# A change to a kernel

A Trainium2 kernel in raw Bass. Each change is traced through the code before it is run; then its result is given, and at the end why.

## The inputs

From the reference program:

~~~python
kernel_name = 'mk_flamingo_gated_d2_seqx_r8_b06e83'
~~~

The reference program's inputs, by name, type and shape:

~~~text
x: float32 [8, 256, 128]
ctx_1024: float32 [8, 512, 128]
g_xattn: float32 [2]
g_ffn: float32 [2]
L0_xattn_Wq: float32 [128, 128]
L0_xattn_bq: float32 [128]
L0_xattn_Wk: float32 [128, 128]
L0_xattn_bk: float32 [128]
L0_xattn_Wv: float32 [128, 128]
L0_xattn_bv: float32 [128]
L0_xattn_Wo: float32 [128, 128]
L0_xattn_bo: float32 [128]
L0_ffn_gate_w: float32 [8, 128]
L0_ffn_gate_b: float32 [8]
L0_ffn_w1: float32 [8, 512, 128]
L0_ffn_b1: float32 [8, 512]
L0_ffn_w2: float32 [8, 128, 512]
L0_ffn_b2: float32 [8, 128]
L1_xattn_sa_wq: float32 [128, 128]
L1_xattn_sa_bq: float32 [128]
L1_xattn_sa_wk: float32 [128, 128]
L1_xattn_sa_bk: float32 [128]
L1_xattn_sa_wv: float32 [128, 128]
L1_xattn_sa_bv: float32 [128]
L1_xattn_ln1_g: float32 [128]
L1_xattn_ln1_b: float32 [128]
L1_xattn_ca_wq: float32 [128, 128]
L1_xattn_ca_bq: float32 [128]
L1_xattn_ca_wk: float32 [128, 128]
L1_xattn_ca_bk: float32 [128]
L1_xattn_ca_wv: float32 [128, 128]
L1_xattn_ca_bv: float32 [128]
L1_xattn_ln2_g: float32 [128]
L1_xattn_ln2_b: float32 [128]
L1_xattn_fc1_w: float32 [128, 512]
L1_xattn_fc1_b: float32 [512]
L1_xattn_fc2_w: float32 [512, 128]
L1_xattn_fc2_b: float32 [128]
L1_xattn_ln3_g: float32 [128]
L1_xattn_ln3_b: float32 [128]
L1_ffn_g1: float32 [128]
L1_ffn_g2: float32 [128]
L1_ffn_wq: float32 [128, 128]
L1_ffn_wk: float32 [128, 32]
L1_ffn_wv: float32 [128, 32]
L1_ffn_wo: float32 [128, 128]
L1_ffn_gate: float32 [128, 4]
L1_ffn_w1: float32 [4, 128, 384]
L1_ffn_w2: float32 [4, 384, 128]
L1_ffn_w3: float32 [4, 128, 384]
~~~

## The kernel

This version passes the check below. Parts that the changes do not touch are left out, as marked.

~~~python
from contextlib import ExitStack
import numpy as np
import concourse.bass as bass
import concourse.mybir as mybir
from concourse.alu_op_type import AluOpType as ALU
F32 = mybir.dt.float32
BF16 = mybir.dt.bfloat16
ACT = mybir.ActivationFunctionType
AX = mybir.AxisListType
P = 128
D = 128
B = 8
SQ = 256
QT = SQ // P
SC = 512
HEADS = 16
HD = D // HEADS
PARTS = 3
ROWS = PARTS * PARTS * HD
MROW = 96
KROWS = MROW + PARTS
GH = 4
NG = HEADS // GH
VW = 32
SCALE = float(HD) ** -0.5
RING = 8
M0 = 1
TWO_ONES = float(np.array(0x3F803F80, np.uint32).view(np.float32))
LQ, LR, LI = 1, 4, 12
BIG = -1.0e30
E0, H0 = 8, 512
E1, H1 = 4, 384
HF = 512
BLK = 512
NBLK = B * SQ // BLK
BT = BLK // P
EPS = 1e-5
EPS_RMS = 1.1920928955078125e-07
class Lin:
    def __init__(self, k, m=0):
        self.k, self.m = k, m
    def __add__(self, o):
        return Lin(self.k + o.k, self.m + o.m) if isinstance(o, Lin) else Lin(self.k + o, self.m)
    def __sub__(self, o):
        return self + (-o)
    def __mul__(self, c):
        return Lin(self.k * c, self.m * c)
    def half(self):
        return Lin(self.k // 2, self.m // 2)
    def odd(self):
        return self.k % 2
    def on(self, j):
        return self.k if j is None or self.m == 0 else j * self.m + self.k
class Att:
    def __init__(self, n, name, keys, own_kv, rope, wo, tail):
        self.n, self.name, self.keys, self.own_kv, self.rope, self.wo, self.tail = n, name, keys, own_kv, rope, wo, tail
        self.kt = keys // P
        self.slots = HEADS * self.kt * SQ // 1024
        self.hps = HEADS // self.slots
        self.gs = self.slots // NG
        self.lead = 2 * self.gs + self.gs // 2
ATTS = [
# ... lines 63 to 69 left out
def att_steps(a, misc0, split_post):
# ... lines 71 to 73 left out
    def number(steps, iters):
        uses = sum(s[3] for s in steps)
        out = []
        for kind, b, arg, use in steps:
            out.append((kind, b, arg, Lin(count[0], uses if iters else 0) if use else None))
            count[0] += use
        if iters:
            count[0] += uses * (iters - 1)
        segs.append((iters, out))
    def s_units(b, s, out, u):
        out.append(("S", b, (s, u), 0))
        if u == 1 and s % gs == gs - 1:
            out.append(("maxsplit", b, s // gs, 0))
    def project(b):
        return [("q", b, None, 1), ("k", b, None, 1)]
    def output(b):
        it = {6: [("ctx", b, 0, 1)], 7: [("ctx", b, 1, 1)], 15: [("nT", b, None, 1)]}
        if a.wo:
            it[8] = [("aT", b, None, 1)]
            it[11] = [("proj", b, None, 1)]
            it[14] = [("apply", b, None, 0)]
        else:
            it[8] = [("resid", b, None, 0)]
            it[12] = [("apply", b, None, 0)]
        return it
    def body(b, first, left):
        items = {p: [] for p in range(16)}
        def put(p, *steps):
            items[p] += list(steps)
        put(M0, ("maxT", b, 1, 1))
        if left >= 1:
            put(LQ, ("loadqk", b + 1, None, 0))
        if not first:
            put(LR, ("loadres", b - 1, None, 0))
        put(M0 + 4, ("maxT", b, 2, 1))
        put(M0 + 8, ("maxT", b, 3, 1))
        if left >= 1:
            put(M0 + 12, ("maxT", b + 1, 0, 1))
        if left >= 2:
            put(2, ("q", b + 2, None, 1), ("qsplit", b + 2, None, 0))
            put(4, ("k", b + 2, None, 1), ("ksplit", b + 2, 0, 0))
            put(5, ("qstore", b + 2, None, 0))
            if a.kt > 2:
                put(9, ("ksplit", b + 2, 1, 0))
            put(10 if a.kt == 2 else 14, ("kstore", b + 2, None, 0))
        if not first:
            for p, st in output(b - 1).items():
                put(p, *st)
        if left >= 1:
            put(10, ("v", b + 1, None, 1))
        if left >= 3:
            put(LI, ("loadin", b + 3, None, 0))
        out = []
        for s in range(sl):
            out.append(("E", b, s, 0))
            t = s + a.lead
            lead = (b, t) if t < sl else (b + 1, t - sl)
            has = t < sl or left >= 1
            if has:
                s_units(*lead, out, 0)
            per = 16 // sl
            out += items[per * s]
            if s >= gs or not first:
                out.append(("AV", b if s >= gs else b - 1, ((s // gs - 1) % NG, s % gs), 0))
            if has:
                s_units(*lead, out, 1)
            if per == 2:
                out += items[per * s + 1]
        return out
    pre = [("loadin", Lin(b), None, 0) for b in range(2)]
    for b in range(2):
        pre += project(Lin(b)) + [("qsplit", Lin(b), None, 0), ("ksplit", Lin(b), 0, 0)]
        if a.kt > 2:
            pre.append(("ksplit", Lin(b), 1, 0))
        pre += [("qstore", Lin(b), None, 0), ("kstore", Lin(b), None, 0)]
        if b == 0:
            pre += [("loadqk", Lin(0), None, 0), ("v", Lin(0), None, 1), ("loadin", Lin(2), None, 0)]
            for s in range(a.lead):
                for u in range(2):
                    s_units(Lin(0), s, pre, u)
    pre.append(("maxT", Lin(0), 0, 1))
    number(pre, None)
    number(body(Lin(0), True, 7), None)
    iters = (B - 4) // 2
    number(body(Lin(1, 2), False, 3) + body(Lin(2, 2), False, 3), iters)
    for b in range(2 * iters + 1, B):
        number(body(Lin(b), False, B - 1 - b), None)
    last = Lin(B - 1)
    post = [st for p, sts in sorted(output(last).items()) for st in sts]
    tail = [("loadres", last, None, 0)] + [("AV", last, (NG - 1, p), 0) for p in range(gs)]
    number(tail if split_post else tail + post, None)
    return segs, post, count[0]
def program(nc, dram, outs):
    es = ExitStack()
    with es:
        def sb(name, shape, dt=F32):
            return es.enter_context(nc.sbuf_tensor(name, shape, dt))
        def sem(name):
            return es.enter_context(nc.semaphore(name))
        def scratch(name, shape, dt=F32):
            return nc.dram_tensor(name, shape, dt, kind="Internal").ap()
        T = B * SQ
# ... lines 176 to 180 left out
        RES = {"att0": ("x", "x1"), "att1": ("z", "y1"), "att2": ("y1", "y2"), "att3": ("z4", "u")}
        NEXT = {"att0": "moe0", "att1": "att2", "att2": "ffn", "att3": "moe1"}
        e_ps = es.enter_context(nc.psum_tensor("e_ps", [P, 2, 1024], F32))
        s_ps = es.enter_context(nc.psum_tensor("s_ps", [P, 2, 512], F32))
        av_ps = es.enter_context(nc.psum_tensor("av_ps", [P, 512], F32))
        misc = es.enter_context(nc.psum_tensor("misc", [P, 512], F32))
        hid_ps = e_ps[:, :, :].rearrange("p a (b c) -> p (a b) c", b=2)
        ident = sb("ident", [P, P])
        identb = sb("identb", [P, P], BF16)
        wts = sb("wts", [P, 16, D])
        WI = {n: i for i, n in enumerate(("att0_q", "att0_k", "att0_v", "att0_o", "att1_q", "att1_k", "att1_v",
# ... lines 192 to 194 left out
        VI = {n: i for i, n in enumerate(("att0_bo", "att0_bv", "att1_bv", "att2_bv", "att1_g", "att1_b",
                                          "att2_g", "att2_b", "ffn_g", "ffn_b", "g1", "att3_g"))}
        cols = sb("cols", [P, 8])
        CI = {n: i for i, n in enumerate(("att0_q", "att0_k", "att1_q", "att1_k", "att2_q", "att2_k", "fc2_b"))}
        qbias = sb("qbias", [P, 8])
        gates = sb("gates", [P, 4])
        tg = sb("tg", [P, 4])
        GI = {"att0": 0, "ffn": 1, "moe0": 2, "moe1": 3}
        ropes = sb("ropes", [P, 4, SQ])
        mask_f = sb("mask_f", [P, 3, P])
# ... lines 205 to 210 left out
        w1_0 = wbig[:, 0:E0 * H0].rearrange("p (e h) -> p e h", e=E0)
        w2_0 = wbig[:, E0 * H0:2 * E0 * H0].rearrange("p (e t d) -> p e t d", e=E0, t=H0 // P)
        w1_1 = wbig[:, 0:E1 * H1].rearrange("p (e h) -> p e h", e=E1)
        w3_1 = wbig[:, E1 * H1:2 * E1 * H1].rearrange("p (e h) -> p e h", e=E1)
        w2_1 = wbig[:, 2 * E1 * H1:3 * E1 * H1].rearrange("p (e t d) -> p e t d", e=E1, t=H1 // P)
        fc1 = wbig[:, 3 * E1 * H1:3 * E1 * H1 + HF]
        fc2 = wbig[:, 3 * E1 * H1 + HF:3 * E1 * H1 + 2 * HF].rearrange("p (t d) -> p t d", t=HF // P)
# ... lines 218 to 222 left out
        sel_f = sb("sel_f", [E0, E0, P])
# ... lines 224 to 230 left out
        OT = sb("OT", [P, 2, NG, SQ])
# ... lines 232 to 257 left out
        fres = OT[:, 0, :, :].rearrange("p a b -> p (a b)").rearrange("p (a t d) -> p a t d", a=2, t=BT)
        fres2 = OT[:, 1, :, :].rearrange("p a b -> p (a b)").rearrange("p (a t d) -> p a t d", a=2, t=BT)
        ft1, ft2, ft3 = (qk[:, SC * n:SC * n + SC].rearrange("p (t d) -> p t d", t=BT) for n in range(3))
# ... lines 261 to 273 left out
        weights_loaded = sem("weights_loaded")
# ... lines 275 to 299 left out
        fin_loaded = [sem("fin_loaded0"), sem("fin_loaded1")]
        f_loaded = [sem("f_loaded0"), sem("f_loaded1")]
        f_stats = sem("f_stats")
        f_rstd = sem("f_rstd")
        f_norm = sem("f_norm")
# ... lines 305 to 314 left out
        plan = []
# ... lines 316 to 318 left out
        hid_at = mask_at = ga_at = gate_at = yb_at = 0
        order = ["norm0", "att0", "moe0", "att1", "att2", "ffn", "att3", "moe1"]
        atts = {a.name: a for a in ATTS}
        for name in order:
# ... lines 323 to 325 left out
                ph["segs"], post, misc_at = att_steps(atts[name], misc_at, name in ("att0", "att2", "att3"))
                stored_at += 2 * 16 * B // 2
            else:
                if name != "norm0":
                    ph["before"], ph["post"] = plan[-1]["att"], post
                ph.update(fstat=fstat_at, fnorm=fnorm_at, fload=fload_at, fin=fin_at, hid=hid_at, mask=mask_at,
                          ga=ga_at, gate=gate_at, y=yb_at)
                misc_at += len(FF_ORDER[name])
                stored_at += 16 * NBLK // 2 * {"norm0": 1, "moe0": 3, "ffn": 3, "moe1": 1}[name]
                fload_at += 16 * NBLK // 2 * {"norm0": 1, "moe0": 1, "ffn": 2, "moe1": 2}[name]
                fin_at += 16 * NBLK // 2 * (name != "norm0")
                fstat_at += NBLK * {"norm0": 1, "moe0": 1, "ffn": 3, "moe1": 0}[name]
                fnorm_at += NBLK * {"norm0": 1, "moe0": 1, "ffn": 1, "moe1": 0}[name]
                hid_at += NBLK * {"norm0": 0, "moe0": E0 * 4, "ffn": 4, "moe1": E1 * 3}[name]
                ga_at += NBLK * {"norm0": 0, "moe0": E0 * 4, "ffn": 0, "moe1": E1 * 3}[name]
                mask_at += NBLK * {"norm0": 0, "moe0": E0, "ffn": 0, "moe1": E1}[name]
                gate_at += NBLK * {"norm0": 0, "moe0": 1, "ffn": 0, "moe1": 1}[name]
                yb_at += NBLK * (name != "norm0")
            plan.append(ph)
        FF = {
            "norm0": dict(misc=1, loads=1, stats=1, norm=1, stores=1),
            "moe0": dict(misc=4, loads=1, stats=1, norm=1, stores=3, experts=E0, tiles=4, lag=4),
            "ffn": dict(misc=2, loads=2, stats=3, norm=1, stores=3, experts=1, tiles=4, lag=4),
            "moe1": dict(misc=3, loads=2, stats=0, norm=0, stores=1, experts=E1, tiles=3, lag=3),
        }
        for f in FF.values():
            f["hid"] = f.get("experts", 0) * f.get("tiles", 0)
        CONSTS = 16 * 6
        WEIGHTS = 16 * (16 + 11)
        WEIGHTS2 = WEIGHTS + 16 * 5
        STORED0 = [next(p["stored"] for p in plan if p["name"] == a.name) for a in ATTS]
        V_USE = {}
        for ph in plan:
            if "att" in ph:
                for iters, steps in ph["segs"]:
                    for st in steps:
                        if st[0] == "v":
                            V_USE[(ph["name"], st[1].k, st[1].m)] = st[3]
        def v_made(a, b):
            if (a.name, b.k, b.m) in V_USE:
                return V_USE[(a.name, b.k, b.m)] + 1
            base = V_USE[(a.name, 2, 2)]
            return Lin(base.k + (b.k - 2) * (base.m // 2) + 1, base.m if b.m else 0)
        def post_misc(ph, k):
            key = (("post", k), 0)
            return Lin(ph["misc"] + FF_ORDER[ph["name"]].index(key)) if key in FF_ORDER[ph["name"]] else None
        def post_step(step_fn, ph, k):
            kind, b, arg, use = ph["post"][k]
            step_fn(ph["before"], kind, b, arg, post_misc(ph, k), None)
        def tail_misc(ph, i):
            return FF_ORDER[ph["name"]].index(("nT", i))
        block = es.enter_context(nc.Block())
        def batch_no(a, b):
            return b + B * a.n
        def group_no(a, b, g):
            return (b + B * a.n) * NG + g
        def slot_no(a, b, s):
            return b * a.slots + (SLOT0[a.n] + s)
        def in_count(a, b):
            per = 16 if a.own_kv else 32
            return b.half() * per + (IN0[a.n] + per)
        def value(eng, c, j):
            return c.on(j) if j is None or c.m == 0 else eng.snap(c.on(j))
        def run_att(eng, ph, step_fn):
            for iters, steps in ph["segs"]:
                if iters:
                    with eng.Fori(0, iters) as j:
                        for st in steps:
                            step_fn(ph["att"], st[0], st[1], st[2], st[3], j)
                else:
                    for st in steps:
                        step_fn(ph["att"], st[0], st[1], st[2], st[3], None)
        @block.sync
        def _(sp):
            n_const = [0]
            def const(dst, src):
                sp.dma_start(dst, src).then_inc(const_loaded, 16)
                n_const[0] += 1
            def weight(dst, src):
                sp.dma_start(dst, src).then_inc(weights_loaded, 16)
            const(ident[:, :], dram["ident"])
            const(mask_f[:, :, :], dram["masks"])
            const(gates[:, 0:2], dram["g_xattn"].partition_broadcast(P))
            const(gates[:, 2:4], dram["g_ffn"].partition_broadcast(P))
            const(cols[:, :], dram["cols"])
            const(sel_f[:, :, :], dram["sel"])
            assert n_const[0] * 16 == CONSTS
            count_regs = [sp.alloc_register(f"count{i}") for i in range(2)]
            def early(c, j, i):
                if j is None or c.m == 0:
                    return c.k
                sp.reg_mov(count_regs[i], c.on(j))
                return count_regs[i]
            def load_fin(name, i):
                sp.dma_start(fin[:, i % 2, :], feat[name][:, i * BLK:(i + 1) * BLK]).then_inc(fin_loaded[i % 2], 16)
            def load_block(ph, i):
                name, f = ph["name"], FF[ph["name"]]
                par = i % 2
                if i >= 2:
                    sp.wait_ge(out_stored[par], ph["stored"] + 16 * f["stores"] * (i // 2))
                if name != "norm0" and i >= 2:
                    load_fin(name, i)
                blk = slice(i * BLK, (i + 1) * BLK)
                for dst, src in {"norm0": [(fres, "x")], "moe0": [(fres, "x1")], "ffn": [(fres, "y2"), (fres2, "x2")],
                                 "moe1": [(fres, "u"), (fres2, "x3")]}[name]:
                    sp.dma_start(dst[:, par, :, :], rows[src][blk, :].rearrange("(t p) d -> p t d", p=P)) \
                        .then_inc(f_loaded[par], 16)
            def store_block(ph, i):
                name, f, par = ph["name"], FF[ph["name"]], i % 2
                blk = slice(i * BLK, (i + 1) * BLK)
                if f["norm"]:
                    sp.wait_ge(misc_drained, ph["misc"] + tail_misc(ph, i) + 1)
                    nxt = {"norm0": "att0", "moe0": "att1", "ffn": "att3"}[name]
                    sp.dma_start(feat[nxt][:, blk], fT[:, :]).then_inc(out_stored[par], 16)
                else:
                    sp.wait_ge(y_ready, ph["y"] + i + 1)
                    sp.wait_ge(f_norm, 3 * NBLK + i + 1)
                for src, dst in {"norm0": [], "moe0": [(ft1, "x2"), (ft2, "z")], "ffn": [(ft2, "x3"), (ft3, "z4")],
                                 "moe1": [(ft1, "out")]}[name]:
                    sp.dma_start(rows[dst][blk, :].rearrange("(t p) d -> p t d", p=P), src[:, :, :]) \
                        .then_inc(out_stored[par], 16)
            def att_step(a, kind, b, arg, m, j):
                n = batch_no(a, b)
                par = b.odd()
                if kind == "loadin":
                    at = value(sp, b, j)
                    if a.name == "att2" and b.m == 0 and b.k <= 3:
                        count = STORED0[1] + 32 * ((b.k // 2 + 1) if b.k < 3 else B // 2)
                        sp.wait_ge(out_stored[par], count)
                        if b.k == 3:
                            sp.wait_ge(out_stored[1 - par], count)
                    if b.m or b.k >= 2:
                        sp.wait_ge(misc_filled, v_made(a, b - 2).on(j))
                    src = feat[a.name].rearrange("p (b c) -> b p c", c=SQ)
                    sp.dma_start(inT[:, par, :], src[at]).then_inc(in_loaded[par], 16)
                    if not a.own_kv:
                        sp.dma_start(ctxT[:, par, :], dram["ctxT"][at]).then_inc(in_loaded[par], 16)
                elif kind == "qstore":
                    before = early(n.half() * 96, j, 0)
                    sp.wait_ge(q_split, (n + 1).on(j))
                    if n.m or n.k >= 2:
                        sp.wait_ge(qk_loaded[par], before)
                    sp.dma_start(q_scr[par].rearrange("t p c -> p t c"), qp[:, :, :]).then_inc(q_stored[par], 16)
                elif kind == "kstore":
                    sp.wait_ge(k_split, (n + 1).on(j))
                    dst = k_scr[par].rearrange("t p c -> p t c")[:, :, 0:a.keys]
                    sp.dma_start(dst[:, 0:3, :], kp[:, :, 0:a.keys]).then_inc(k_stored[par], 16)
                    sp.dma_start(dst[:, 3:5, :], kp[:, 0:2, 0:a.keys]).then_inc(k_stored[par], 16)
                elif kind == "loadqk":
                    stored_q = early((n.half() + 1) * 16, j, 0)
                    stored_k = early((n.half() + 1) * 32, j, 1)
                    if b.m or b.k >= 2:
                        used = value(sp, slot_no(a, b - 1, 0), j)
                        sp.wait_ge(e_filled, used)
                    if a.n == 0 and b.m == 0 and b.k == 0:
                        sp.wait_ge(operands_set, 1)
                    sp.wait_ge(q_stored[par], stored_q)
                    q_src = q_scr[par].rearrange("t (d h) c -> (t d) h c", h=HEADS)
                    k_src = k_scr[par].rearrange("t (d h) c -> (t d) h c", h=HEADS)
                    w = PARTS * HD
                    for r in range(PARTS):
                        sp.dma_start(Qst[w * r:w * r + w, par, :, :], q_src).then_inc(qk_loaded[par], 16)
                    sp.wait_ge(k_stored[par], stored_k)
                    for r in range(PARTS):
                        sp.dma_start(Kst[w * r:w * r + w, par, :, 0:a.keys],
                                     k_src[HD * r:HD * r + w, :, 0:a.keys]).then_inc(qk_loaded[par], 16)
                elif kind == "maxT":
                    sp.wait_ge(misc_drained, (m + 1).on(j))
                    sp.dma_start(Qst[MROW:MROW + PARTS, par, GH * arg:GH * arg + GH, :], mrow[:, arg % 2, :]) \
                        .then_inc(rows_landed[arg % 2], 16)
                elif kind == "loadres":
                    src = rows[RES[a.name][0]].rearrange("(b t p) d -> b p t d", p=P, t=QT)
                    sp.dma_start(res[:, par, :, :], src[b.on(j)]).then_inc(res_loaded[par], 16)
                elif kind == "nT":
                    at = value(sp, b, j)
                    sp.wait_ge(misc_drained, (m + 1).on(j))
                    dst = rows[RES[a.name][1]].rearrange("(b t p) d -> b p t d", p=P, t=QT)
                    own = newres if a.tail != "affine" else normed
                    sp.dma_start(dst[at], own[:, par, :, :]).then_inc(out_stored[par], 16)
                    dst = feat[NEXT[a.name]].rearrange("p (b c) -> b p c", c=SQ)
                    sp.dma_start(dst[at], nT[:, :]).then_inc(out_stored[par], 16)
            for ph in plan:
                if "post" in ph:
                    first = STORED0[ph["before"].n]
                    sp.wait_ge(out_stored[0], first + 64)
                    sp.wait_ge(out_stored[1], first + 64)
                    load_fin(ph["name"], 0)
                    load_fin(ph["name"], 1)
                    for k, st in enumerate(ph["post"]):
                        att_step(ph["before"], st[0], st[1], st[2], post_misc(ph, k), None)
                if ph["stored"] and not (ph["name"] == "att2"):
                    sp.wait_ge(out_stored[0], ph["stored"])
                    sp.wait_ge(out_stored[1], ph["stored"])
                if ph["name"] == "norm0":
                    load_block(ph, 0)
                    load_block(ph, 1)
                    for n, i in WI.items():
                        weight(wts[:, i, :], dram["wts"][i])
                    weight(vecs[:, :, :].rearrange("p a b -> p (a b)"),
                           dram["vecs"].rearrange("a b -> (a b)").partition_broadcast(P))
                    weight(ropes[:, :, :], dram["ropes"])
                    weight(gw0[:, :], dram["gw0"])
                    weight(gb0[:, :], dram["gb0"].partition_broadcast(P))
                    weight(iota[:, :], dram["iota"].partition_broadcast(P))
                    weight(b1_0[:, :, :], dram["b1_0"])
                    weight(b2_0[:, :], dram["b2_0"])
                    weight(w1_0[:, :, :], dram["w1_0"])
                    weight(w2_0[:, :, :, :], dram["w2_0"])
                    weight(fc1b[:, :], dram["fc1b"])
                    weight(gw1[:, :], dram["gw1"])
                    for i in range(NBLK):
                        store_block(ph, i)
                        if i + 2 < NBLK:
                            load_block(ph, i + 2)
                elif "att" in ph:
                    if ph["name"] == "att1":
                        weight(w1_1[:, :, :], dram["w1_1"])
                        weight(w3_1[:, :, :], dram["w3_1"])
                        weight(w2_1[:, :, :, :], dram["w2_1"])
                        weight(fc1[:, :], dram["fc1"])
                        weight(fc2[:, :, :], dram["fc2"])
                    run_att(sp, ph, att_step)
                else:
                    load_block(ph, 0)
                    load_block(ph, 1)
                    for i in range(NBLK):
                        store_block(ph, i)
                        if i + 2 < NBLK:
                            load_block(ph, i + 2)
            sp.wait_ge(out_stored[0], plan[-1]["stored"] + 16 * NBLK // 2)
            sp.wait_ge(out_stored[1], plan[-1]["stored"] + 16 * NBLK // 2)
        @block.gpsimd
        def _(po):
# ... lines 559 to 562 left out
            def ones_rows():
                po.drain()
                po.memset(Kst[MROW:P, :, :, :].bitcast(F32), TWO_ONES).then_inc(operands_set, 1)
            def split(src, parts, r, c0, c1, sem_in, count, j):
                po.drain()
                po.wait_ge(sem_in, count)
                po.tensor_tensor(r[:, c0:c1], src[:, c0:c1], parts[:, 0, c0:c1], ALU.subtract)
                po.drain()
                po.tensor_copy(parts[:, 1, c0:c1], r[:, c0:c1])
                po.drain()
                return po.tensor_tensor(parts[:, 2, c0:c1], r[:, c0:c1], parts[:, 1, c0:c1], ALU.subtract)
            def att_step(a, kind, b, arg, m, j):
                n = batch_no(a, b)
                if kind == "qsplit":
                    split(qf, qp, rq, 0, SQ, q_ready, (n + 1).on(j), j).then_inc(q_split, 1)
                elif kind == "ksplit":
                    last = split(kf, kp, rk, SQ * arg, SQ * arg + SQ, k_ready, (n + 1).on(j), j)
                    if arg == a.kt // 2 - 1:
                        last.then_inc(k_split, 1)
                elif kind == "maxsplit":
                    g = group_no(a, b, arg)
                    po.drain()
                    po.wait_ge(s_drained, (slot_no(a, b, (arg + 1) * a.gs) * 2).on(j))
                    if g.m or g.k >= 4:
                        po.wait_ge(rows_landed[arg % 2], (g.half() * 16 - 16).on(j))
                    src = nmax[:, arg, :, :]
                    r3 = mres[:, 0, :].rearrange("p (a b) -> p a b", a=QT)
                    r4 = mres[:, 1, :].rearrange("p (a b) -> p a b", a=QT)
                    dst = mparts[:, arg, :, :, :]
                    po.tensor_tensor(dst[:, :, 0, :], src, zero8, ALU.add)
                    po.drain()
                    po.tensor_tensor(r3, src, dst[:, :, 0, :], ALU.subtract)
                    po.drain()
                    po.tensor_copy(dst[:, :, 1, :], r3)
                    po.drain()
                    po.tensor_tensor(dst[:, :, 2, :], r3, dst[:, :, 1, :], ALU.subtract).then_inc(max_split, 1)
                elif kind in ("resid", "proj"):
                    po.drain()
                    po.wait_ge(stats_ready, (n + 1).on(j))
                    rsqrt(QT, 2 if a.tail == "rms" else 1).then_inc(rstd_ready, 1)
            def rsqrt(t, how):
                if how == 2:
                    po.tensor_tensor(rin[:, 0:t], mv[:, 0:t, 0], mv[:, 0:t, 0], ALU.mult)
                    po.drain()
                    po.tensor_tensor(rin[:, 0:t], rin[:, 0:t], mv[:, 0:t, 1], ALU.add)
                    po.drain()
                    po.tensor_tensor(rin[:, 0:t], rin[:, 0:t], epss[:, 1, 0:t], ALU.add)
                else:
                    po.tensor_tensor(rin[:, 0:t], mv[:, 0:t, 1], epss[:, 0, 0:t], ALU.add)
                po.drain()
                return po.tensor_tensor(rstd[:, 0:t], rin[:, 0:t], nhalf[:, 0:t], ALU.pow)
            for ph in plan:
                if "att" in ph:
                    run_att(po, ph, att_step)
                else:
# ... lines 618 to 620 left out
                    for i in range(NBLK):
                        for s in range(f["stats"]):
                            po.drain()
                            po.wait_ge(f_stats, ph["fstat"] + i * f["stats"] + s + 1)
                            rms = ph["name"] == "ffn" and s == 2
                            rsqrt(BT, 2 if rms else 1).then_inc(f_rstd, 1)
# ... lines 627 to 629 left out
        def _(act):
            act.wait_ge(const_loaded, CONSTS)
            act.activation(tg[:, :], gates[:, :], ACT.Tanh)
            act.activation(maskb[:, :, :], mask_f[:, :, :], ACT.Copy)
            act.activation(sel_b[:, :, :], sel_f[:, :, :], ACT.Copy)
            act.activation(identb[:, :], ident[:, :], ACT.Copy)
            act.activation(qbias[:, :], cols[:, :], ACT.Copy, scale=SCALE).then_inc(consts_made, 1)
            act.wait_ge(consts_made, 1)
            def att_step(a, kind, b, arg, m, j):
                n = batch_no(a, b)
                par = b.odd()
                if kind == "E":
                    c = slot_no(a, b, arg)
                    act.wait_ge(e_filled, (c + 1).on(j))
                    back = arg - RING
                    if b.m or b.k > 0 or back >= 0:
                        gb = group_no(a, b, 0) + back // a.gs
                        act.wait_ge(av_filled, (gb + 1).on(j))
                    act.activation(prob[:, arg % RING, :], e_ps[:, arg % 2, :], ACT.Exp).then_inc(probs_ready, 1)
                elif kind == "AV" and arg[1] == a.gs - 1:
                    act.wait_ge(av_filled, (group_no(a, b, arg[0]) + 1).on(j))
                    act.activation(OT[:, par, arg[0], :], av_ps[:, 0:SQ], ACT.Copy).then_inc(av_drained, 1)
                elif kind == "q" and not a.rope:
                    act.wait_ge(misc_filled, (m + 1).on(j))
                    if n.m or n.k >= 1:
                        act.wait_ge(q_stored[1 - par], ((n + 1).half() * 16).on(j))
                    c = CI[a.name + "_q"]
                    act.activation(qf[:, :], misc[:, 0:SQ], ACT.Identity, bias=qbias[:, c:c + 1], scale=SCALE)
                    act.activation(qp[:, 0, :], misc[:, 0:SQ], ACT.Identity, bias=qbias[:, c:c + 1], scale=SCALE) \
                        .then_inc(q_ready, 1)
                    act.wait_ge(q_ready, (n + 1).on(j))
                    act.sem_inc(misc_drained, 1)
                elif kind == "k" and not a.rope:
                    act.wait_ge(misc_filled, (m + 1).on(j))
                    if n.m or n.k >= 1:
                        act.wait_ge(k_stored[1 - par], ((n + 1).half() * 32).on(j))
                    c = CI[a.name + "_k"]
                    act.activation(kf[:, 0:a.keys], misc[:, 0:a.keys], ACT.Identity, bias=cols[:, c:c + 1])
                    act.activation(kp[:, 0, 0:a.keys], misc[:, 0:a.keys], ACT.Identity, bias=cols[:, c:c + 1]) \
                        .then_inc(k_ready, 1)
                    act.wait_ge(k_ready, (n + 1).on(j))
                    act.sem_inc(misc_drained, 1)
                elif kind == "maxT":
                    gn = group_no(a, b, arg)
                    act.wait_ge(misc_filled, (m + 1).on(j))
                    if gn.m or gn.k >= 2:
                        act.wait_ge(rows_landed[arg % 2], (gn.half() * 16).on(j))
                    act.activation(mrow[:, arg % 2, :], misc[0:PARTS * GH, :].bitcast(BF16)[:, 0:SQ], ACT.Copy) \
                        .then_inc(misc_drained, 1)
                elif kind == "aT":
                    act.wait_ge(misc_filled, (m + 1).on(j))
                    act.activation(aT[:, :], misc[:, 0:SQ], ACT.Copy).then_inc(misc_drained, 1)
                elif kind == "nT":
                    act.wait_ge(misc_filled, (m + 1).on(j))
                    act.wait_ge(out_stored[1 - par], ((b + 1).half() * 32 + STORED0[a.n]).on(j))
                    act.activation(nT[:, :], misc[:, 0:SQ], ACT.Copy).then_inc(misc_drained, 1)
            def ff_block(ph):
                name, f = ph["name"], FF[ph["name"]]
                for kind, i in FF_STEPS[name]:
# ... lines 689 to 703 left out
                    elif isinstance(kind, tuple) and kind[0] == "h":
# ... lines 705 to 717 left out
                        else:
                            if c >= 8:
                                act.wait_ge(gated_ready, NBLK * E0 * 4 + c - 7)
                            act.activation(hid[:, c % 8, :], hid_ps[:, 2 * (c % 2), :], ACT.Silu) \
                                .then_inc(hid_ready, 1)
            for n, ph in enumerate(plan):
                if n == 1:
                    act.wait_ge(weights_loaded, WEIGHTS)
                if "att" in ph:
                    run_att(act, ph, att_step)
# ... lines 728 to 730 left out
        def _(ve):
# ... lines 732 to 734 left out
            ve.wait_ge(consts_made, 1)
            def stats_of(src, t):
                ve.drain()
                for i in range(t):
                    ve.bn_stats(stats[:, i, :], src[:, i, :])
                ve.drain()
                for i in range(t):
                    last = ve.bn_aggr(mv[:, i, :], stats[:, i, :])
                return last
            def apply_norm(dst, src, t, rms=False):
                for i in range(t):
                    if rms:
                        last = ve.tensor_scalar(dst[:, i, :], src[:, i, :], rstd[:, i:i + 1], None, ALU.mult)
                    else:
                        last = ve.tensor_scalar(dst[:, i, :], src[:, i, :], mv[:, i, 0:1], rstd[:, i:i + 1],
                                                ALU.subtract, ALU.mult)
                return last
            def over(v, t):
                return vecs[:, VI[v], :].unsqueeze(1).to_broadcast([P, t, D])
            def att_step(a, kind, b, arg, m, j):
# ... lines 755 to 809 left out
                elif kind in ("resid", "proj"):
# ... lines 811 to 816 left out
                    else:
# ... lines 818 to 825 left out
                        else:
                            ve.tensor_tensor(new, src, old, ALU.add).then_inc(misc_drained, 1)
                    stats_of(newres[:, par, :, :], QT).then_inc(stats_ready, 1)
                elif kind == "apply":
                    ve.drain()
                    ve.wait_ge(rstd_ready, (n + 1).on(j))
                    dst = normed[:, par, :, :]
                    if a.tail == "gate":
                        apply_norm(dst, newres[:, par, :, :], QT).then_inc(norm_ready, 1)
                    else:
                        t3 = tmp[:, 0:SQ].rearrange("p (t d) -> p t d", t=QT)
# ... lines 837 to 858 left out
            def ff_block(ph):
                name, f = ph["name"], FF[ph["name"]]
                for kind, i in FF_STEPS[name]:
                    if kind[0] == "post":
                        post_step(att_step, ph, kind[1])
                        continue
                    par = i % 2
                    idx = ph["misc"] + (FF_ORDER[name].index((kind, i)) if (kind, i) in FF_ORDER[name] else 0)
                    loaded = ph["fload"] + 16 * f["loads"] * (i // 2 + 1)
                    stored = ph["stored"] + 16 * f["stores"] * ((i + 1) // 2)
                    if kind == "norm":
                        ve.wait_ge(f_loaded[par], loaded)
                        stats_of(fres[:, par, :, :], BT).then_inc(f_stats, 1)
                        ve.wait_ge(f_rstd, ph["fstat"] + i + 1)
                        if i:
                            ve.wait_ge(misc_filled, ph["misc"] + i)
                        apply_norm(ft3, fres[:, par, :, :], BT).then_inc(f_norm, 1)
                    elif kind == "gate":
                        ve.wait_ge(misc_filled, idx + 1)
                        e = f["experts"]
                        src = misc[:, 0:BT * e].rearrange("p (t e) -> p t e", e=e)
                        ve.drain()
                        if name == "moe0":
                            ve.tensor_tensor(lg[:, :, :], src, gb0[:, :].unsqueeze(1).to_broadcast([P, BT, E0]),
                                             ALU.add).then_inc(misc_drained, 1)
                        else:
# ... lines 885 to 947 left out
                    elif kind == "back":
                        ve.wait_ge(misc_filled, idx + 1)
                        ve.wait_ge(f_loaded[par], loaded)
                        ve.wait_ge(out_stored[1 - par], stored)
                        src = misc[:, :].rearrange("p (t d) -> p t d", t=BT)
                        g = tg[:, GI[name]:GI[name] + 1]
                        ve.drain()
                        if name == "moe0":
                            ve.scalar_tensor_tensor(out=ft1[:, :, :], in0=src, scalar=g, in1=fres[:, par, :, :],
                                                    op0=ALU.mult, op1=ALU.add).then_inc(misc_drained, 1)
                            stats_of(ft1, BT).then_inc(f_stats, 1)
                        elif name == "ffn":
                            ve.tensor_tensor(ft1[:, :, :], src, fres[:, par, :, :], ALU.add).then_inc(misc_drained, 1)
                            stats_of(ft1, BT).then_inc(f_stats, 1)
                        else:
                            ve.tensor_tensor(ft2[:, :, :], src, fres[:, par, :, :], ALU.add).then_inc(misc_drained, 1)
                            ve.drain()
                            ve.scalar_tensor_tensor(out=ft1[:, :, :], in0=ft2[:, :, :], scalar=g,
                                                    in1=fres2[:, par, :, :], op0=ALU.mult, op1=ALU.add) \
                                .then_inc(f_norm, 1)
                    elif kind == "tail2":
                        ve.wait_ge(f_rstd, ph["fstat"] + i * f["stats"] + 1)
                        if name == "moe0":
                            if i:
                                ve.wait_ge(misc_filled, ph["misc"] + FF_ORDER[name].index(("nT", i - 1)) + 1)
                            apply_norm(ft2, ft1, BT).then_inc(f_norm, 1)
                        else:
                            t3 = tmp[:, :].rearrange("p (t d) -> p t d", t=BT)
# ... lines 976 to 981 left out
                            ve.scalar_tensor_tensor(out=ft2[:, :, :], in0=t3, scalar=tg[:, GI["ffn"]:GI["ffn"] + 1],
                                                    in1=fres2[:, par, :, :], op0=ALU.mult, op1=ALU.add)
                            stats_of(ft2, BT).then_inc(f_stats, 1)
                    elif kind == "tail3":
                        ve.wait_ge(f_rstd, ph["fstat"] + i * f["stats"] + 2)
                        apply_norm(ft3, ft2, BT)
                        stats_of(ft3, BT).then_inc(f_stats, 1)
                    elif kind == "tail4":
                        ve.wait_ge(f_rstd, ph["fstat"] + i * f["stats"] + 3)
                        t3 = tmp[:, :].rearrange("p (t d) -> p t d", t=BT)
                        apply_norm(tmp[:, :].rearrange("p (t d) -> p t d", t=BT), ft3, BT, rms=True)
                        ve.drain()
                        ve.tensor_tensor(ft1[:, :, :], t3, over("g1", BT), ALU.mult).then_inc(f_norm, 1)
            for ph in plan:
                if "att" in ph:
# ... lines 997 to 1000 left out
        def _(pe):
            pe.wait_ge(consts_made, 1)
            def take_misc(m, j):
                if m.m or m.k > 0:
                    pe.wait_ge(misc_drained, m.on(j))
# ... lines 1006 to 1114 left out
            def ff_block(ph):
                name, f = ph["name"], FF[ph["name"]]
                ybase = {"moe0": 0, "ffn": 1, "moe1": 2}.get(name, 0)
                for kind, i in FF_STEPS[name]:
# ... lines 1119 to 1125 left out
                    if kind == "nT":
                        src = {"norm0": ft3, "moe0": ft2, "ffn": ft1}[name]
                        pe.wait_ge(f_norm, ph["fnorm"] + i + 1)
                        for t in range(BT):
                            last = pe.transpose(misc[:, t * P:t * P + P], src[:, t, :], ident[:, :])
                        last.then_inc(misc_filled, 1)
                    elif kind == "gate":
                        pe.wait_ge(fin_loaded[par], ph["fin"] + 16 * (i // 2 + 1))
                        e = f["experts"]
                        gw = gw0 if name == "moe0" else gw1
# ... lines 1136 to 1165 left out
                    elif isinstance(kind, tuple) and kind[0] == "h":
# ... lines 1167 to 1174 left out
                        else:
                            if name == "ffn" and t == 0:
                                pe.wait_ge(fin_loaded[par], ph["fin"] + 16 * (i // 2 + 1))
                                if ph["y"] + i:
                                    pe.wait_ge(y_ready, ph["y"] + i)
# ... lines 1180 to 1183 left out
                    elif isinstance(kind, tuple) and kind[0] == "down":
# ... lines 1185 to 1193 left out
                        first = e == 0 and t == 0 and name != "moe0"
                        end = e == f["experts"] - 1 and t == f["tiles"] - 1
                        mm = pe.matmul(av_ps[:, :], w, src, start=first, stop=end)
                        mm.then_inc(gated_used, 1)
                        if end:
                            pe.wait_ge(gated_used, ph["hid"] + c + 1)
                            pe.sem_inc(y_filled, 1)
                    elif kind == "back":
                        pe.wait_ge(y_ready, ph["y"] + i + 1)
                        for t in range(BT):
                            last = pe.transpose(misc[:, t * P:t * P + P], ysb[:, t * P:t * P + P], ident[:, :])
                        last.then_inc(misc_filled, 1)
            for n, ph in enumerate(plan):
                if n == 1:
                    pe.wait_ge(weights_loaded, WEIGHTS)
                if ph["name"] == "ffn":
                    pe.wait_ge(weights_loaded, WEIGHTS2)
                if "att" in ph:
                    run_att(pe, ph, att_step)
                else:
                    ff_block(ph)
def ff_steps(name, experts, tiles, lag):
    out = []
    if name == "norm0":
        for i in range(NBLK):
            out += [("norm", i), ("nT", i)]
        return out
    def tail(i):
        if name == "moe1":
            return [("back", i)]
        if name == "moe0":
            return [("back", i), ("tail2", i), ("nT", i)]
        return [("back", i), ("tail2", i), ("tail3", i), ("tail4", i), ("nT", i)]
    def gate(i):
        return [("gate", i), ("choose", i), ("spread", i)] if name != "ffn" else []
# ... lines 1229 to 1257 left out
POST_AT = {"moe0": (2, 5), "ffn": (4, 6), "moe1": (1, 3)}
FF_STEPS = {"norm0": ff_steps("norm0", 0, 0, 0), "moe0": ff_steps("moe0", E0, 4, 4), "ffn": ff_steps("ffn", 1, 4, 4),
            "moe1": ff_steps("moe1", E1, 3, 2)}
POST_USES = {"moe0": (0, 1, 2, 3, 5), "ffn": (0, 1, 4), "moe1": (0, 1, 2, 3, 5)}
FF_ORDER = {n: [s for s in st if s[0] in ("nT", "gate", "spread", "back")
                or (s[0][0] == "post" and s[0][1] in POST_USES[n])] for n, st in FF_STEPS.items()}
def kernel(**inputs):
# ... lines 1265 to 1274 left out
    wts = np.stack([
        a["L0_xattn_Wq"].T[:, perm], a["L0_xattn_Wk"].T[:, perm], a["L0_xattn_Wv"].T, a["L0_xattn_Wo"].T,
        a["L1_xattn_sa_wq"][:, perm], a["L1_xattn_sa_wk"][:, perm], a["L1_xattn_sa_wv"],
        a["L1_xattn_ca_wq"][:, perm], a["L1_xattn_ca_wk"][:, perm], a["L1_xattn_ca_wv"],
        a["L1_ffn_wq"][:, perm], a["L1_ffn_wq"][:, swap], a["L1_ffn_wk"][:, kv_of], a["L1_ffn_wk"][:, kv_swap],
        a["L1_ffn_wv"][:, v_of], a["L1_ffn_wo"]])
# ... lines 1281 to 1283 left out
    cols = np.stack([a["L0_xattn_bq"][perm], a["L0_xattn_bk"][perm], a["L1_xattn_sa_bq"][perm],
                     a["L1_xattn_sa_bk"][perm], a["L1_xattn_ca_bq"][perm], a["L1_xattn_ca_bk"][perm],
                     a["L1_xattn_fc2_b"], a["L1_xattn_fc2_b"]], axis=1)
# ... lines 1287 to 1294 left out
    masks = np.stack([np.where(k > i, BIG, 0.0), np.where(i > k, BIG, 0.0), np.full((P, P), BIG)], axis=1)
    sel = np.zeros((E0, E0, P), f32)
# ... lines 1297 to 1317 left out
    dram = {n: nc.dram_tensor(f"in_{n}", v.shape, mybir.dt.from_np(v.dtype), kind="ExternalInput").ap()
            for n, v in host.items()}
    out = nc.dram_tensor("out", (B * SQ, D), F32, kind="ExternalOutput").ap()
# ... lines 1321 to 1324 left out
~~~

## The check

Each version is built for the chip and then run in the instruction-level simulator with its race detector on. The run must end, and the outputs must be finite and agree with the reference within bounds. A version can fail by a data race, a semaphore race, a deadlock, NaN or inf, wrong values, a read of memory that it has not written, or a refusal by the build. The simulator fills memory that was never written with NaN and refuses most reads of bytes that still belong to an earlier tile.

## Change 1, to the kernel above

~~~diff
--- before.py
+++ after.py
@@ -123,6 +123,8 @@
             put(10, ("v", b + 1, None, 1))
         if left >= 3:
             put(LI, ("loadin", b + 3, None, 0))
+        if b.m == 0 and a.n < 2:
+            put(7, ("weights", b, None, 0))
         out = []
         for s in range(sl):
             out.append(("E", b, s, 0))
@@ -145,13 +147,13 @@
         pre += project(Lin(b)) + [("qsplit", Lin(b), None, 0), ("ksplit", Lin(b), 0, 0)]
         if a.kt > 2:
             pre.append(("ksplit", Lin(b), 1, 0))
-        pre += [("qstore", Lin(b), None, 0), ("kstore", Lin(b), None, 0)]
         if b == 0:
-            pre += [("loadqk", Lin(0), None, 0), ("v", Lin(0), None, 1), ("loadin", Lin(2), None, 0)]
-            for s in range(a.lead):
-                for u in range(2):
-                    s_units(Lin(0), s, pre, u)
-    pre.append(("maxT", Lin(0), 0, 1))
+            pre += [("qstore", Lin(b), None, 0), ("kstore", Lin(b), None, 0), ("loadqk", Lin(0), None, 0),
+                    ("v", Lin(0), None, 1), ("loadin", Lin(2), None, 0)]
+    for s in range(a.lead):
+        for u in range(2):
+            s_units(Lin(0), s, pre, u)
+    pre += [("qstore", Lin(1), None, 0), ("kstore", Lin(1), None, 0), ("maxT", Lin(0), 0, 1)]
     number(pre, None)
     number(body(Lin(0), True, 7), None)
     iters = (B - 4) // 2
@@ -351,8 +353,9 @@
         for f in FF.values():
             f["hid"] = f.get("experts", 0) * f.get("tiles", 0)
         CONSTS = 16 * 6
-        WEIGHTS = 16 * (16 + 11)
-        WEIGHTS2 = WEIGHTS + 16 * 5
+        WEIGHTS = 16 * (1 + 9 - 1)
+        WEIGHTS0 = WEIGHTS + 16 * 8
+        WEIGHTS2 = WEIGHTS0 + 16 * 5
         STORED0 = [next(p["stored"] for p in plan if p["name"] == a.name) for a in ATTS]
         V_USE = {}
         for ph in plan:
@@ -403,13 +406,6 @@
                 n_const[0] += 1
             def weight(dst, src):
                 sp.dma_start(dst, src).then_inc(weights_loaded, 16)
-            const(ident[:, :], dram["ident"])
-            const(mask_f[:, :, :], dram["masks"])
-            const(gates[:, 0:2], dram["g_xattn"].partition_broadcast(P))
-            const(gates[:, 2:4], dram["g_ffn"].partition_broadcast(P))
-            const(cols[:, :], dram["cols"])
-            const(sel_f[:, :, :], dram["sel"])
-            assert n_const[0] * 16 == CONSTS
             count_regs = [sp.alloc_register(f"count{i}") for i in range(2)]
             def early(c, j, i):
                 if j is None or c.m == 0:
@@ -421,15 +417,23 @@
             def load_block(ph, i):
                 name, f = ph["name"], FF[ph["name"]]
                 par = i % 2
-                if i >= 2:
+                if i >= 2 and name != "norm0":
                     sp.wait_ge(out_stored[par], ph["stored"] + 16 * f["stores"] * (i // 2))
                 if name != "norm0" and i >= 2:
                     load_fin(name, i)
                 blk = slice(i * BLK, (i + 1) * BLK)
-                for dst, src in {"norm0": [(fres, "x")], "moe0": [(fres, "x1")], "ffn": [(fres, "y2"), (fres2, "x2")],
+                for dst, src in {"norm0": [(fres if i < 2 else fres2, "x")], "moe0": [(fres, "x1")], "ffn": [(fres, "y2"), (fres2, "x2")],
                                  "moe1": [(fres, "u"), (fres2, "x3")]}[name]:
                     sp.dma_start(dst[:, par, :, :], rows[src][blk, :].rearrange("(t p) d -> p t d", p=P)) \
                         .then_inc(f_loaded[par], 16)
+            load_block(plan[0], 0)
+            const(ident[:, :], dram["ident"])
+            const(mask_f[:, :, :], dram["masks"])
+            const(gates[:, 0:2], dram["g_xattn"].partition_broadcast(P))
+            const(gates[:, 2:4], dram["g_ffn"].partition_broadcast(P))
+            const(cols[:, :], dram["cols"])
+            const(sel_f[:, :, :], dram["sel"])
+            assert n_const[0] * 16 == CONSTS
             def store_block(ph, i):
                 name, f, par = ph["name"], FF[ph["name"]], i % 2
                 blk = slice(i * BLK, (i + 1) * BLK)
@@ -447,7 +451,19 @@
             def att_step(a, kind, b, arg, m, j):
                 n = batch_no(a, b)
                 par = b.odd()
-                if kind == "loadin":
+                if kind == "weights":
+                    if a.n == 0:
+                        q = {0: 0, 5: 1, 6: 2, 7: 3}[b.k]
+                        ex = slice(q * E0 // 4, (q + 1) * E0 // 4)
+                        weight(w1_0[:, ex, :], dram["w1_0"][:, ex, :])
+                        weight(w2_0[:, ex, :, :], dram["w2_0"][:, ex, :, :])
+                    elif b.k == 0:
+                        weight(fc1[:, :], dram["fc1"])
+                        weight(fc2[:, :, :], dram["fc2"])
+                    else:
+                        dst, src = {5: (w1_1, "w1_1"), 6: (w3_1, "w3_1"), 7: (w2_1, "w2_1")}[b.k]
+                        weight(dst, dram[src])
+                elif kind == "loadin":
                     at = value(sp, b, j)
                     if a.name == "att2" and b.m == 0 and b.k <= 3:
                         count = STORED0[1] + 32 * ((b.k // 2 + 1) if b.k < 3 else B // 2)
@@ -517,10 +533,9 @@
                     sp.wait_ge(out_stored[0], ph["stored"])
                     sp.wait_ge(out_stored[1], ph["stored"])
                 if ph["name"] == "norm0":
-                    load_block(ph, 0)
-                    load_block(ph, 1)
-                    for n, i in WI.items():
-                        weight(wts[:, i, :], dram["wts"][i])
+                    for i in range(1, NBLK):
+                        load_block(ph, i)
+                    weight(wts[:, :, :], dram["wts"].rearrange("w p d -> p w d"))
                     weight(vecs[:, :, :].rearrange("p a b -> p (a b)"),
                            dram["vecs"].rearrange("a b -> (a b)").partition_broadcast(P))
                     weight(ropes[:, :, :], dram["ropes"])
@@ -529,21 +544,11 @@
                     weight(iota[:, :], dram["iota"].partition_broadcast(P))
                     weight(b1_0[:, :, :], dram["b1_0"])
                     weight(b2_0[:, :], dram["b2_0"])
-                    weight(w1_0[:, :, :], dram["w1_0"])
-                    weight(w2_0[:, :, :, :], dram["w2_0"])
                     weight(fc1b[:, :], dram["fc1b"])
                     weight(gw1[:, :], dram["gw1"])
                     for i in range(NBLK):
                         store_block(ph, i)
-                        if i + 2 < NBLK:
-                            load_block(ph, i + 2)
                 elif "att" in ph:
-                    if ph["name"] == "att1":
-                        weight(w1_1[:, :, :], dram["w1_1"])
-                        weight(w3_1[:, :, :], dram["w3_1"])
-                        weight(w2_1[:, :, :, :], dram["w2_1"])
-                        weight(fc1[:, :], dram["fc1"])
-                        weight(fc2[:, :, :], dram["fc2"])
                     run_att(sp, ph, att_step)
                 else:
                     load_block(ph, 0)
@@ -868,11 +873,12 @@
                     stored = ph["stored"] + 16 * f["stores"] * ((i + 1) // 2)
                     if kind == "norm":
                         ve.wait_ge(f_loaded[par], loaded)
-                        stats_of(fres[:, par, :, :], BT).then_inc(f_stats, 1)
+                        x = (fres if i < 2 else fres2)[:, par, :, :]
+                        stats_of(x, BT).then_inc(f_stats, 1)
                         ve.wait_ge(f_rstd, ph["fstat"] + i + 1)
                         if i:
                             ve.wait_ge(misc_filled, ph["misc"] + i)
-                        apply_norm(ft3, fres[:, par, :, :], BT).then_inc(f_norm, 1)
+                        apply_norm(ft3, x, BT).then_inc(f_norm, 1)
                     elif kind == "gate":
                         ve.wait_ge(misc_filled, idx + 1)
                         e = f["experts"]
@@ -1206,6 +1212,8 @@
             for n, ph in enumerate(plan):
                 if n == 1:
                     pe.wait_ge(weights_loaded, WEIGHTS)
+                if ph["name"] == "moe0":
+                    pe.wait_ge(weights_loaded, WEIGHTS0)
                 if ph["name"] == "ffn":
                     pe.wait_ge(weights_loaded, WEIGHTS2)
                 if "att" in ph:
~~~

### Trace

1. The diff, hunk by hunk.
 - body: a "weights" step at position 7 when `b.m == 0 and a.n < 2`, with use 0.
 - pre: qstore(1) and kstore(1) move behind the S units, which move behind project(1); touches q_scr, k_scr, qp, kp.
 - Constants: WEIGHTS becomes 16*(1+9-1), WEIGHTS0 is new, WEIGHTS2 is rebased.
 - Const DMAs move behind `load_block(plan[0], 0)`.
 - load_block: the out_stored wait is dropped for norm0; blocks 2 and 3 go to fres2.
 - SP att_step: "weights" loads quarters of w1_0/w2_0, then fc1, fc2, w1_1, w3_1, w2_1.
 - norm0 on SP: blocks 1 to 3 are loaded up front; wts is one DMA; two big weights and the interleaved loads are removed.
 - att1: its weight block is removed.
 - VectorE norm: reads fres or fres2.
 - PE: waits for WEIGHTS0 before moe0.

2. The weights step. With B = 8, `iters = (B - 4) // 2` is 2. Bodies with m = 0 are b = 0, 5, 6, 7, and the loop bodies carry m = 2. The dictionary `{0: 0, 5: 1, 6: 2, 7: 3}[b.k]` covers exactly those. With 8 or 16 slots, per is 2 or 1, and item 7 is emitted in both cases. The use is 0, so misc numbering does not move. The att_step chains of VectorE and PE are partly left out; the printed chains of ScalarE and GpSimd have no branch for it and skip it.

3. Extents in wbig. In att0, w1_0 is elements 0 to 4096 and w2_0 is 4096 to 8192; quarters of two experts cover all eight. In att1, fc1 starts at 3*4*384 = 4608 and fc2 ends at 5632, inside the old w2_0. Could moe0 still be reading it? Before run_att for att1, SP waits `out_stored[0]` and `out_stored[1]` for ph["stored"], the count including moe0's stores. The last moe0 stores follow its last down matmuls through back, tail2 and nT. That reuse closes.

4. Reordered pre. PE order becomes q0, k0, v0, q1, k1, then the S units. Does v0's number change relative to loadin(2)? It is still used third, and loadin(2) waits `v_made(a, b - 2)`, computed from the same plan. ScalarE's q1 waits `q_stored[1 - par]`, met by qstore(0), which SP issues earlier. SP's qstore(1) waits q_split of batch 1, which needs q1 only. No cycle appears on these lines. The drains and S waits are partly left out, and no verdict rests on them.

5. fres2 as a norm0 target. It is `OT[:, 1]`; fres is `OT[:, 0]`, with `fres[:, par]` one half of it. Blocks 0, 1, 2, 3 take fres half 0, fres half 1, fres2 half 0, fres2 half 1. Distinct bytes, so the dropped out_stored wait is not needed for the bytes. VectorE's `x = (fres if i < 2 else fres2)[:, par, :, :]` names the same places. The bytes agree; the semaphore is a separate question.

6. The removed wait, `if i >= 2 and name != "norm0":`. It stood between the load of block i and that of block i - 2. NBLK = 8*256/512 = 4. SP now issues load 0 (f_loaded[0] += 16), six consts, load 1 (f_loaded[1]), load 2 (f_loaded[0]), load 3 (f_loaded[1]), with no wait in between. VectorE for block 0 does `ve.wait_ge(f_loaded[par], loaded)` with loaded = 0 + 16*1*(0//2+1) = 16.

7. Can 16 be reached without block 0 in full? Both DMAs raise f_loaded[0] to 32 in total. The Trainium skill's page on DMA says each of the up to 16 engines posts its own +1 when its share lands, that engines finish independently, and that two DMAs in flight on one semaphore let the later one's early increments fill the earlier one's count. So 12 increments from block 0 and 4 from block 2 give 16. Being issued first on the same SP queue does not order completion. Does any line hold load 2 back? Between the loads stand only const DMAs, and consts_made is waited on by other engines, not by SP. In the earlier code load 2 waited for the store of block 0, which follows norm 0 through f_norm, PE and misc_drained. That chain is gone. Block 1 against block 3 on f_loaded[1] is the same. The wait for 16 can be met by different increments, and block 1's `stats_of` can read fres half 1 before it has landed.

8. Last trips: blocks 2 and 3 wait for 32, the whole total, so those are sound. Only blocks 0 and 1 wait for half of it.

9. The weight counts. DMAs to weights_loaded in norm0: wts, vecs, ropes, gw0, gb0, iota, b1_0, b2_0, fc1b, gw1, ten in all, 160. `WEIGHTS = 16 * (1 + 9 - 1)` is 144. The earlier constant matched: 16 wts DMAs plus 11 is 27. So the new constant is one DMA short. At n == 1, ScalarE and PE pass at 144 with 16 of the 160 increments missing; that wait alone does not show wts or vecs landed.

10. The later levels inherit it. att0 adds 4*2 = 8 DMAs, so the total is 288, while WEIGHTS0 = 144 + 128 = 272. PE may enter moe0 with part of the last w2_0 quarter in flight. WEIGHTS2 = 352 against 368, so w2_1 may be unfinished too, unless another line orders it.

11. Other new accesses: `dram["wts"].rearrange("w p d -> p w d")` into [P, 16, D] matches in shape and keeps d contiguous. `gates`, `cols` and `sel_f` are still covered by 6*16 = CONSTS. Store order on out_stored in norm0 depends on the fT copy, whose waits lie in left-out lines.

12. Weighing. Two faults of the same kind stand: f_loaded with two loads in flight behind a wait for half their sum, and weights_loaded with a wait 16 short of its issued total. Both are waits that different increments can meet, and the first is reached at the first norm block. A data race on fres follows from the first. The forecast is a semaphore race, with a data race as the second likelihood.

Verdict before the run: it fails with a semaphore race (chance of passing: 4 in 100).

### Result

The version failed with a semaphore race.

~~~text
SemaphoreRace: DVE (I-5915) waits for semaphore $137 f_loaded1 >= 16, which can be met by SP (I-59) (incremented it to 16) and also by SP (I-61) (incremented it to 32): on hardware the wait may pass after either.
~~~

## Trying a fix

Step 7 found it. `f_loaded1` is `f_loaded[1]`: DVE's I-5915, block 1's norm, waits for 16; by that step's pairing, SP's I-59 and I-61 are loads 1 and 3. Steps 9 and 10 found the sibling slip: `WEIGHTS` counts nine of ten DMAs. Both need mending.

~~~diff
--- before.py
+++ after.py
@@ -354,5 +354,5 @@
             f["hid"] = f.get("experts", 0) * f.get("tiles", 0)
         CONSTS = 16 * 6
-        WEIGHTS = 16 * (1 + 9 - 1)
+        WEIGHTS = 16 * (1 + 9)
         WEIGHTS0 = WEIGHTS + 16 * 8
         WEIGHTS2 = WEIGHTS0 + 16 * 5
@@ -418,5 +418,7 @@
                 name, f = ph["name"], FF[ph["name"]]
                 par = i % 2
-                if i >= 2 and name != "norm0":
+                if i >= 2 and name == "norm0":
+                    sp.wait_ge(f_loaded[par], ph["fload"] + 16 * f["loads"] * (i // 2))
+                elif i >= 2:
                     sp.wait_ge(out_stored[par], ph["stored"] + 16 * f["stores"] * (i // 2))
                 if name != "norm0" and i >= 2:
~~~

Loads 2 and 3 now follow the full landing of loads 0 and 1, so their increments come after those that DVE's wait for 16 counts. The loads still precede the norm0 stores and need no store. The weight levels become 160, 288 and 368, matching the DMAs issued, with later ones behind the waits. Left-out waits on `out_stored` and the reordered stores remain the risk, a moderate one. Chance of passing: 83 in 100.

The patched version passed the check.

The pass confirms the patch as a whole; no run tested the `WEIGHTS` hunk alone, and the patched version was not run on a chip. The SP wait cures the race: load i is issued after all 16 increments of load i - 2. It gives up having loads 0 and 2, or 1 and 3, in flight together, and SP's later weight DMAs queue behind the wait. Separate semaphores for blocks 2 and 3 would keep that overlap.

## Why change 1 failed

The Trainium skill's DMA page gives the deciding rule: two DMAs in flight on one semaphore let the later one's early +1s fill the earlier one's count. Before the change, load i waited on `out_stored[par]` for block i - 2's store, which follows VectorE's wait through `f_norm`, the transposes and `misc_drained`. On a chip, which was not tried, statistics could be taken from a block not fully landed.

The trace in hindsight. The forecast was right, and step 7 decided it. Step 12 has the fault reached at the first norm block, which the message does not bear out: it names block 1's wait, and why it does not report `f_loaded[0]` is not shown.

Recounted, steps 9 and 10 hold: 160 issued against 144, then 288 against 272, then 368 against 352. No message reports that second fault; the patched version sets `WEIGHTS` to 160, and the later levels follow. Step 4 left drains and S waits open, and step 11 the fT copy. The failing run settles neither; the patched version passed with both unchanged.

To carry over. When a change drops a wait so that several loads are in flight, check each wait on a semaphore they share: it is sound if every increment that the wait does not count is ordered after the wait, or after the increments that it counts. When DMAs are merged or moved, recount the DMAs behind each wait constant.
